# A change to a kernel

A Trainium2 kernel in Tile for eight cores. Each change is traced through the code before it is run; then its result is given, and at the end why.

## The inputs

From the reference program:

~~~python
kernel_name = 'mk_xattn_ffn_d1_seqx_r4_45e52d'
~~~

The reference program's inputs, by name, type and shape, before any split over the cores:

~~~text
x: bfloat16 [16, 112, 1024]
ctx_4096: bfloat16 [16, 375, 1024]
L0_xattn_wq: bfloat16 [1024, 1024]
L0_xattn_wk: bfloat16 [256, 1024]
L0_xattn_wv: bfloat16 [256, 1024]
L0_xattn_wo: bfloat16 [1024, 1024]
L0_xattn_ln_w: bfloat16 [1024]
L0_ffn_weight: bfloat16 [1024, 1024]
L0_ffn_bias: bfloat16 [1024]
L0_ffn_gate_w: bfloat16 [8, 1024]
L0_ffn_in_channel_scale: bfloat16 [8, 1024]
L0_ffn_out_channel_scale: bfloat16 [8, 1024]
~~~

## The kernel

This version passes the check below.

~~~python
import concourse.bass as bass
import concourse.tile as tile
from concourse import mybir
from concourse.masks import make_identity
BF = mybir.dt.bfloat16
F32 = mybir.dt.float32
ACT = mybir.ActivationFunctionType
ALU = mybir.AluOpType
AX = mybir.AxisListType
R8 = ("core_a", "core_b", "hbm")
def input_shard_spec():
    return {
        "x": (R8, None, None),
        "ctx_4096": (R8, None, None),
    }
def kernel(tc, ins, outs):
    nc = tc.nc
    out = outs[0]
    NB, Q, S, D = 2, 112, 375, 1024
    KT, ST = 8, 3
    SK = 125
    SCALE = 1.0 / (32.0 ** 0.5)
    x_d, c_d = ins["x"], ins["ctx_4096"]
    from contextlib import ExitStack
    with ExitStack() as es:
        sb = es.enter_context(tc.sbuf_pool(name="sb", bufs=1))
        wk = es.enter_context(tc.sbuf_pool(name="wk", bufs=2))
        rb_p = es.enter_context(tc.sbuf_pool(name="rb", bufs=1))
        pa = es.enter_context(tc.psum_pool(name="pa", bufs=2))
        ps = es.enter_context(tc.psum_pool(name="ps", bufs=2))
        po_p = es.enter_context(tc.psum_pool(name="po", bufs=2))
        es.enter_context(tc.manual_schedule(engines={mybir.EngineType.PE}))
        early = ExitStack()
        early.enter_context(tc.manual_schedule(engines={mybir.EngineType.PE, mybir.EngineType.Activation}))
        cflat = c_d.rearrange("b s d -> (b s) d")
        SP = 384
        COFF = [0, NB * S - SP]
        CSH = [0, S - (NB * S - SP)]
        cT = [sb.tile([128, KT, SP], BF, name=f"cT{b}") for b in range(NB)]
        wkT = sb.tile([128, KT, 256], BF, name="wkT")
        wvT = sb.tile([128, KT, 256], BF, name="wvT")
        wqN_t = rb_p.tile([128, 2, KT, 512], BF, tag="A", name="wqN")
        wqT_t = rb_p.tile([128, 2, KT, 512], BF, tag="B", name="wqT")
        woT = [sb.tile([128, KT, 512], BF, name=f"woT{h}") for h in range(2)]
        wfT = [sb.tile([128, KT, 512], BF, name=f"wfT{h}") for h in range(2)]
        x_sb = sb.tile([Q, NB, D], BF, name="x_sb")
        lnr = sb.tile([KT, 128], BF, name="lnr")
        gw = sb.tile([8, D], BF, name="gw")
        ics = sb.tile([8, D], BF, name="ics")
        ocs = sb.tile([8, D], BF, name="ocs")
        bias = sb.tile([Q, D], BF, name="bias")
        def ldT(eng, dst, src):
            eng.dma_start_transpose(out=dst, in_=src)
        wq_d, wk_d = ins["L0_xattn_wq"], ins["L0_xattn_wk"]
        ldT(nc.sync, wkT[:, 0:4, :], wk_d[:, 0:512])
        ldT(nc.sync, cT[0][:, 0:4, :], cflat[COFF[0]:COFF[0] + SP, 0:512])
        ldT(nc.sync, wkT[:, 4:8, :], wk_d[:, 512:1024])
        ldT(nc.sync, cT[0][:, 4:8, :], cflat[COFF[0]:COFF[0] + SP, 512:1024])
        nc.sync.dma_start(out=x_sb[:], in_=x_d.rearrange("b q d -> q b d"))
        ldT(nc.sync, wvT[:], ins["L0_xattn_wv"][:, :])
        ldT(nc.sync, wqN_t[:, 0, 0:4, :], wq_d[0:512, 0:512])
        ldT(nc.sync, wqN_t[:, 0, 4:8, :], wq_d[0:512, 512:1024])
        ldT(nc.sync, wqN_t[:, 1], wq_d[512:1024, :])
        ldT(nc.sync, cT[1][:], cflat[COFF[1]:COFF[1] + SP, :])
        for h in range(2):
            ldT(nc.sync, woT[h][:], ins["L0_xattn_wo"][h * 512:(h + 1) * 512, :])
        for h in range(2):
            ldT(nc.sync, wfT[h][:], ins["L0_ffn_weight"][h * 512:(h + 1) * 512, :])
        junk = sb.tile([128, 512], BF, name="junk")
        nc.vector.memset(junk[:], 0.0)
        ones = sb.tile([128, 32], BF, name="ones")
        nc.vector.memset(ones[:], 1.0)
        ident = sb.tile([128, 128], BF, name="ident")
        make_identity(nc, ident[:])
        nc.gpsimd.dma_start(out=lnr[:], in_=ins["L0_xattn_ln_w"].rearrange("(k p) -> k p", p=128))
        for late in (gw, ics, ocs, bias):
            nc.gpsimd.tensor_copy(late[0:1, 0:1], cT[0][0:1, 7, 0:1])
        nc.gpsimd.dma_start(out=gw[:], in_=ins["L0_ffn_gate_w"][:, :])
        nc.gpsimd.dma_start(out=ics[:], in_=ins["L0_ffn_in_channel_scale"][:, :])
        nc.gpsimd.dma_start(out=ocs[:], in_=ins["L0_ffn_out_channel_scale"][:, :])
        nc.gpsimd.dma_start(out=bias[:], in_=ins["L0_ffn_bias"][:].unsqueeze(0).to_broadcast([Q, D]))
        nc.scalar.preload_act_table_set("natural_log_exp_and_others")
        def warm(n, cols=512):
            pw = po_p.tile([128, 512], F32, tag="po")
            for _ in range(n):
                nc.tensor.matmul(pw[:, :cols], lhsT=junk[:, 0:128], rhs=junk[:, :cols], start=True, stop=True)
        kT = sb.tile([128, 2, NB, S], BF, name="kT")
        v_sb = sb.tile([SK, NB * ST, 256], BF, name="v_sb")
        xnT = sb.tile([128, KT, NB, Q], BF, name="xnT")
        qT = sb.tile([128, 2, NB, 4, Q], BF, name="qT")
        attnT = sb.tile([128, NB, 8, Q], BF, name="attnT")
        gwT = sb.tile([128, KT, 8], BF, name="gwT")
        lnwf = sb.tile([128, KT], F32, name="lnwf")
        mine = [sb.tile([Q, D], BF, name=f"mine{b}") for b in range(NB)]
        def kmm(pk, b, gh, ks):
            for k in ks:
                nc.tensor.matmul(pk[:], lhsT=wkT[:, k, gh * 128:(gh + 1) * 128], rhs=cT[b][:, k, CSH[b]:CSH[b] + S],
                                 start=(k == 0), stop=(k == KT - 1))
        def kproj(b, gh):
            pk = pa.tile([128, S], F32, tag="pa")
            kmm(pk, b, gh, range(KT))
            nc.vector.tensor_copy(kT[:, gh, b, :], pk[:])
        def vproj(b, t, eng=None):
            c0 = CSH[b] + t * SK
            pv_ = pa.tile([SK, 256], F32, tag="pa")
            for k in range(KT):
                nc.tensor.matmul(pv_[:], lhsT=cT[b][:, k, c0:c0 + SK], rhs=wvT[:, k, :],
                                 start=(k == 0), stop=(k == KT - 1))
            if eng == "a":
                nc.scalar.copy(v_sb[:, b * ST + t, :], pv_[:])
            else:
                nc.vector.tensor_copy(v_sb[:, b * ST + t, :], pv_[:])
        def mean_rstd(srcs, mul, eps):
            st = wk.tile([Q, 2, 6], F32, tag="st")
            for h in range(2):
                nc.vector.bn_stats(st[:, h, :], srcs[h])
            mv = wk.tile([Q, 2], F32, tag="mv")
            nc.vector.bn_aggr(mv[:], st[:].rearrange("p a b -> p (a b)"))
            rs = wk.tile([Q, 1], F32, tag="rs")
            nc.vector.tensor_scalar(rs[:], mv[:, 1:2], mul, eps, ALU.mult, ALU.add)
            nc.scalar.activation(rs[:], rs[:], ACT.Ln)
            nc.scalar.activation(rs[:], rs[:], ACT.Exp, scale=-0.5)
            return mv, rs
        def xnorm(b):
            mv, rs = mean_rstd([x_sb[:, b, h * 512:(h + 1) * 512] for h in range(2)], 1.0 + 1e-5, 1e-10)
            xn = wk.tile([Q, D], BF, tag="xn")
            nc.vector.tensor_scalar(xn[:], x_sb[:, b, :], mv[:, 0:1], rs[:], ALU.subtract, ALU.mult)
            return xn
        def xtr(b, xn):
            pt = pa.tile([128, KT, 128], BF, tag="pa")
            for k in range(KT):
                nc.tensor.transpose(pt[:, k, :Q], xn[:, k * 128:(k + 1) * 128], ident[:Q, :Q])
            if b == 1:
                nc.scalar.copy(xnT[:, :, b, :], pt[:, :, :Q])
            else:
                nc.vector.tensor_copy(xnT[:, :, b, :], pt[:, :, :Q])
        def permute(gh, k, eng):
            o = wqT_t[:, gh, k, :].rearrange("p (r g d) -> p g r d", r=4, g=4)
            i = wqN_t[:, gh, k, :].rearrange("p (g r d) -> p g r d", r=4, g=4)
            if eng == "a":
                nc.scalar.activation(o, i, ACT.Copy, scale=lnwf[:, k:k + 1])
            else:
                nc.vector.tensor_scalar(o, i, lnwf[:, k:k + 1], None, ALU.mult)
        def qmm(dst, gh, r, ks):
            for k in ks:
                nc.tensor.matmul(dst, lhsT=wqT_t[:, gh, k, r * 128:r * 128 + 128], rhs=xnT[:, k],
                                 start=(k == 0), stop=(k == KT - 1))
        def qproj1(gh, r):
            pq = pa.tile([128, NB, Q], F32, tag="pa")
            qmm(pq[:], gh, r, range(KT))
            nc.vector.tensor_copy(qT[:, gh, :, r, :], pq[:])
        eTs = {}
        def score(b, gh, g2, t):
            if (b, gh) not in eTs:
                eTs[b, gh] = wk.tile([SK, ST, 4, 4, Q], BF, tag="eT", name=f"eT{b}{gh}")
            eT = eTs[b, gh]
            sc = ps.tile([SK, 2, 512], F32, tag="sc", name="sc")
            for g1 in range(2):
                g = g2 * 2 + g1
                pr = slice(g * 32, g * 32 + 32)
                nc.tensor.matmul(sc[:, g1, :4 * Q], lhsT=kT[pr, gh, b, t * SK:(t + 1) * SK],
                                 rhs=qT[pr, gh, b].rearrange("p r q -> p (r q)"), start=True, stop=True)
            nc.scalar.activation(eT[:, t, g2 * 2:g2 * 2 + 2].rearrange("p g r q -> p g (r q)"),
                                 sc[:, :, :4 * Q], ACT.Exp, scale=SCALE)
        def pv(b, gh, g2):
            eT = eTs[b, gh]
            po = po_p.tile([128, 2, 2 * Q], F32, tag="po", name="po")
            for t in range(ST):
                for r in range(4):
                    pr = slice(r * 32, r * 32 + 32)
                    nc.tensor.matmul(po[pr, 1, :], lhsT=ones[:SK, :], rhs=eT[:, t, 2 * g2:2 * g2 + 2, r, :],
                                     start=(t == 0), stop=(t == ST - 1), tile_position=(0, r * 32))
            for g in (2 * g2, 2 * g2 + 1):
                for t in range(ST):
                    for r in range(4):
                        pr = slice(r * 32, r * 32 + 32)
                        vc = (gh * 4 + g) * 32
                        nc.tensor.matmul(po[pr, 0, (g % 2) * Q:(g % 2 + 1) * Q], lhsT=v_sb[:, b * ST + t, vc:vc + 32], rhs=eT[:, t, g, r, :],
                                         start=(t == 0), stop=(t == ST - 1), tile_position=(0, r * 32))
            dT = wk.tile([128, 7, 32], F32, tag="dT", name="dT")
            nc.vector.transpose(dT[:].rearrange("p a b -> p (a b)"), po[:, 1, :])
            rc = wk.tile([128, 7], F32, tag="rc", name="rc")
            nc.vector.reciprocal(rc[:], dT[:, :, 0])
            nc.vector.tensor_copy(dT[:], rc[:].unsqueeze(2).to_broadcast([128, 7, 32]))
            rr = wk.tile([128, 2 * Q], F32, tag="rr", name="rr")
            nc.vector.transpose(rr[:], dT[:].rearrange("p a b -> p (a b)"))
            g0 = gh * 4 + g2 * 2
            nc.vector.tensor_tensor(attnT[:, b, g0:g0 + 2, :].rearrange("p g q -> p (g q)"), po[:, 0, :], rr[:], ALU.mult)
        def sign_act(h, k, n):
            nc.scalar.activation(wfT[h][:, k:k + n, :], wfT[h][:, k:k + n, :], ACT.Sign)
        def gates():
            pt = pa.tile([128, KT, 8], BF, tag="pa", name="pt")
            for k in range(KT):
                nc.tensor.transpose(pt[:, k, :], gw[:, k * 128:(k + 1) * 128], ident[:8, :8])
            nc.vector.tensor_copy(gwT[:], pt[:])
        def omm(pp, b, h, ts):
            for t in ts:
                nc.tensor.matmul(pp[:], lhsT=attnT[:, b, t, :], rhs=woT[h][:, t, :],
                                 start=(t == 0), stop=(t == KT - 1))
        def oadd(pp, x1, b, h):
            hs = slice(h * 512, h * 512 + 512)
            nc.vector.tensor_tensor(x1[:, hs], pp[:], x_sb[:, b, hs], ALU.add)
        def new_x1(b):
            return wk.tile([Q, D], F32, tag="x1", name=f"x1_{b}")
        def new_pp():
            return pa.tile([Q, 512], F32, tag="pa", name="pp")
        st = [dict() for _ in range(NB)]
        def ffn_ln(b, x1):
            d = st[b]
            d["x1b"] = wk.tile([Q, D], F32, tag="x1b", name="x1b")
            mv, rs = mean_rstd([x1[:, h * 512:(h + 1) * 512] for h in range(2)], 1.0, 1e-5)
            xf = wk.tile([Q, D], BF, tag="xf", name="xf")
            nc.vector.tensor_scalar(xf[:], x1[:], mv[:, 0:1], rs[:], ALU.subtract, ALU.mult)
            nc.gpsimd.tensor_tensor(d["x1b"][:], x1[:], bias[:], ALU.add)
            d["xf"] = xf
        def ffn_tr(b):
            d = st[b]
            pt = pa.tile([128, KT, 128], BF, tag="pa", name="pt")
            for k in range(KT):
                nc.tensor.transpose(pt[:, k, :Q], d["xf"][:, k * 128:(k + 1) * 128], ident[:Q, :Q])
            d["xfT"] = wk.tile([128, KT, Q], BF, tag="xfT", name="xfT")
            nc.vector.tensor_copy(d["xfT"][:], pt[:, :, :Q])
        def ffn_gate(b):
            d = st[b]
            pl = po_p.tile([Q, 8], F32, tag="po", name="pl")
            for k in range(KT):
                nc.tensor.matmul(pl[:], lhsT=d["xfT"][:, k, :], rhs=gwT[:, k, :], start=(k == 0), stop=(k == KT - 1))
            nm = wk.tile([Q, 1], F32, tag="nm", name="nm")
            nc.vector.tensor_reduce(nm[:], pl[:], AX.X, ALU.max, negate=True)
            rt = wk.tile([Q, 8], F32, tag="rt", name="rt")
            sm = wk.tile([Q, 1], F32, tag="sm", name="sm")
            nc.scalar.activation(rt[:], pl[:], ACT.Exp, bias=nm[:], accum_out=sm[:])
            nc.vector.reciprocal(sm[:], sm[:])
            d["rb"] = wk.tile([Q, 8], BF, tag="rb", name="rb")
            nc.vector.tensor_scalar(d["rb"][:], rt[:], sm[:], None, ALU.mult)
        def ffn_rt(b):
            d = st[b]
            pt = po_p.tile([8, Q], BF, tag="po", name="ptr")
            nc.tensor.transpose(pt[:], d["rb"][:], ident[:Q, :Q])
            d["rT"] = wk.tile([8, Q], BF, tag="rT", name="rT")
            nc.vector.tensor_copy(d["rT"][:], pt[:])
        def ffn_scale(b):
            d = st[b]
            d["gT"] = wk.tile([128, KT, Q], BF, tag="gT", name="gT")
            pi = ps.tile([128, 2, 512], F32, tag="sc", name="pi")
            for h in range(2):
                for k in range(4):
                    kk = h * 4 + k
                    nc.tensor.matmul(pi[:, h, k * Q:(k + 1) * Q], lhsT=ics[:, kk * 128:(kk + 1) * 128], rhs=d["rT"][:], start=True, stop=True)
                nc.vector.tensor_tensor(d["gT"][:, h * 4:h * 4 + 4, :].rearrange("p k q -> p (k q)"), pi[:, h, :4 * Q],
                                        d["xfT"][:, h * 4:h * 4 + 4, :].rearrange("p k q -> p (k q)"), ALU.mult)
            pz = ps.tile([Q, 2, 512], F32, tag="sc", name="pz")
            for h in range(2):
                nc.tensor.matmul(pz[:, h, :], lhsT=d["rT"][:], rhs=ocs[:, h * 512:(h + 1) * 512], start=True, stop=True)
            d["osc"] = wk.tile([Q, 2, 512], F32, tag="osc", name="osc")
            nc.scalar.copy(d["osc"][:], pz[:])
        def ffn_mm(b, h, ks=range(KT)):
            d = st[b]
            hs = slice(h * 512, h * 512 + 512)
            if ks[0] == 0:
                d["py"] = pa.tile([Q, 512], F32, tag="pa", name="py")
            py = d["py"]
            for k in ks:
                nc.tensor.matmul(py[:], lhsT=d["gT"][:, k, :], rhs=wfT[h][:, k, :], start=(k == 0), stop=(k == KT - 1))
            if ks[-1] != KT - 1:
                return
            ym = wk.tile([Q, 512], F32, tag="ym", name="ym")
            nc.vector.tensor_tensor(ym[:], py[:], d["osc"][:, h, :], ALU.mult)
            nc.vector.tensor_tensor(mine[b][:, hs], ym[:], d["x1b"][:, hs], ALU.add)
        every = [None, None]
        ov = out.rearrange("(r b) q d -> b q r d", b=NB)
        def gather(b):
            every[b] = rb_p.tile([Q, 8, D], BF, tag="AB"[b], name=f"every{b}")
            with tc.collective(replica_groups=[list(range(8))], shared_outs=[every[b][:]], sems=1) as cc:
                (recv,) = cc.sems
                inc = cc.remote_dma_broadcast_einops(every[b][:], mine[b][:], remote_sem=recv, repeat="R p f -> S p R f")
                cc.wait_inc(recv, inc, acquire=[every[b][:]])
            nc.sync.dma_start(out=ov[b], in_=every[b][:])
        warm(8)
        pks = [pa.tile([128, S], F32, tag="pa", name=f"pk{gh}") for gh in range(2)]
        for gh in range(2):
            kmm(pks[gh], 0, gh, range(0, 4))
        warm(6)
        for gh in range(2):
            kmm(pks[gh], 0, gh, range(4, 8))
            nc.vector.tensor_copy(kT[:, gh, 0, :], pks[gh][:])
        pt = po_p.tile([128, KT], BF, tag="po", name="ptl")
        nc.tensor.transpose(pt[:], lnr[:], ident[:KT, :KT])
        nc.vector.tensor_copy(lnwf[:], pt[:])
        gates()
        warm(8)
        xn0 = xnorm(0)
        xn1 = xnorm(1)
        for t in range(ST):
            vproj(0, t, "a" if t == 2 else None)
        xtr(0, xn0)
        xtr(1, xn1)
        warm(2)
        for k in range(KT):
            permute(0, k, "vvvvvava"[k])
        pqs = [ps.tile([128, 2, 512], F32, tag="sc", name=f"pq{i}") for i in range(2)]
        for k in range(KT):
            for r in range(4):
                qmm(pqs[r // 2][:, r % 2, :NB * Q], 0, r, [k])
        for i in range(2):
            o = qT[:, 0, :, 2 * i:2 * i + 2, :].rearrange("p b r q -> p r b q")
            i_ = pqs[i][:, :, :NB * Q].rearrange("p r (b q) -> p r b q", b=NB)
            if i == 0:
                nc.vector.tensor_copy(o, i_)
            else:
                nc.scalar.copy(o, i_)
        for k in range(KT):
            permute(1, k, "v")
        x1s = [None, None]
        def o0(h):
            def f():
                if h == 0:
                    x1s[0] = new_x1(0)
                pp = new_pp()
                omm(pp, 0, h, range(KT))
                oadd(pp, x1s[0], 0, h)
            return f
        L = lambda f, *a: (lambda: f(*a))
        fills = {
            1: [L(qproj1, 1, 0)], 2: [L(qproj1, 1, 1)], 3: [L(qproj1, 1, 2)], 4: [L(qproj1, 1, 3)],
            5: [], 6: [L(pv, 0, 0, 0)], 7: [L(pv, 0, 0, 1)], 8: [L(kproj, 1, 0)],
            9: [], 10: [L(kproj, 1, 1)], 11: [], 12: [L(vproj, 1, 0)], 13: [L(pv, 0, 1, 0)], 14: [L(vproj, 1, 1)],
            15: [L(pv, 0, 1, 1)], 16: [L(vproj, 1, 2), L(sign_act, 0, 0, 2)], 17: [],
            18: [L(pv, 1, 0, 0), L(sign_act, 0, 2, 2)], 19: [L(pv, 1, 0, 1)], 20: [o0(0), L(sign_act, 0, 4, 2)],
            21: [], 22: [o0(1), L(sign_act, 0, 6, 2)],
        }
        n = 0
        for (b, gh) in ((0, 0), (0, 1), (1, 0), (1, 1)):
            for g2 in range(2):
                for t in range(ST):
                    score(b, gh, g2, t)
                    for f in fills.get(n, []):
                        f()
                    n += 1
        early.close()
        ffn_ln(0, x1s[0])
        for k in range(0, KT, 2):
            sign_act(1, k, 2)
        pv(1, 1, 0)
        pv(1, 1, 1)
        ffn_tr(0)
        x1 = new_x1(1)
        pps = [new_pp(), new_pp()]
        omm(pps[0], 1, 0, range(0, 6))
        ffn_gate(0)
        omm(pps[1], 1, 1, range(0, 6))
        ffn_rt(0)
        for h in range(2):
            omm(pps[h], 1, h, range(6, 8))
            oadd(pps[h], x1, 1, h)
        ffn_scale(0)
        ffn_ln(1, x1)
        ffn_mm(0, 0)
        ffn_tr(1)
        ffn_mm(0, 1, range(0, 4))
        ffn_gate(1)
        ffn_mm(0, 1, range(4, 8))
        gather(0)
        ffn_rt(1)
        warm(3)
        ffn_scale(1)
        ffn_mm(1, 0)
        ffn_mm(1, 1)
        gather(1)
~~~

## The check

Each version is built for the chip and then run in the instruction-level simulator with its race detector on. The run must end, and the outputs must be finite and agree with the reference within bounds. A version can fail by a data race, a semaphore race, a deadlock, NaN or inf, wrong values, a read of memory that it has not written, or a refusal by the build. The simulator fills memory that was never written with NaN and refuses most reads of bytes that still belong to an earlier tile. Tile gives a tile its slot at its first write; tiles of one tag take their slots in the order in which the code first writes them, while other ready work may be reordered; a deadlock over slots is found when the kernel is built.

## Change 1, to the kernel above

~~~diff
--- before.py
+++ after.py
@@ -27,8 +27,7 @@
         wk = es.enter_context(tc.sbuf_pool(name="wk", bufs=2))
         rb_p = es.enter_context(tc.sbuf_pool(name="rb", bufs=1))
         pa = es.enter_context(tc.psum_pool(name="pa", bufs=2))
-        ps = es.enter_context(tc.psum_pool(name="ps", bufs=2))
-        po_p = es.enter_context(tc.psum_pool(name="po", bufs=2))
+        ps = es.enter_context(tc.psum_pool(name="ps", bufs=3))
         es.enter_context(tc.manual_schedule(engines={mybir.EngineType.PE}))
         early = ExitStack()
         early.enter_context(tc.manual_schedule(engines={mybir.EngineType.PE, mybir.EngineType.Activation}))
@@ -81,7 +80,7 @@
         nc.gpsimd.dma_start(out=bias[:], in_=ins["L0_ffn_bias"][:].unsqueeze(0).to_broadcast([Q, D]))
         nc.scalar.preload_act_table_set("natural_log_exp_and_others")
         def warm(n, cols=512):
-            pw = po_p.tile([128, 512], F32, tag="po")
+            pw = ps.tile([128, 512], F32, tag="sc", name="pw")
             for _ in range(n):
                 nc.tensor.matmul(pw[:, :cols], lhsT=junk[:, 0:128], rhs=junk[:, :cols], start=True, stop=True)
         kT = sb.tile([128, 2, NB, S], BF, name="kT")
@@ -150,21 +149,21 @@
             qmm(pq[:], gh, r, range(KT))
             nc.vector.tensor_copy(qT[:, gh, :, r, :], pq[:])
         eTs = {}
-        def score(b, gh, g2, t):
+        def score(b, gh, t):
             if (b, gh) not in eTs:
                 eTs[b, gh] = wk.tile([SK, ST, 4, 4, Q], BF, tag="eT", name=f"eT{b}{gh}")
             eT = eTs[b, gh]
-            sc = ps.tile([SK, 2, 512], F32, tag="sc", name="sc")
-            for g1 in range(2):
-                g = g2 * 2 + g1
+            scs = [ps.tile([SK, 2, 512], F32, tag="sc", name="sc") for _ in range(2)]
+            for g in range(4):
                 pr = slice(g * 32, g * 32 + 32)
-                nc.tensor.matmul(sc[:, g1, :4 * Q], lhsT=kT[pr, gh, b, t * SK:(t + 1) * SK],
+                nc.tensor.matmul(scs[g // 2][:, g % 2, :4 * Q], lhsT=kT[pr, gh, b, t * SK:(t + 1) * SK],
                                  rhs=qT[pr, gh, b].rearrange("p r q -> p (r q)"), start=True, stop=True)
-            nc.scalar.activation(eT[:, t, g2 * 2:g2 * 2 + 2].rearrange("p g r q -> p g (r q)"),
-                                 sc[:, :, :4 * Q], ACT.Exp, scale=SCALE)
+            for g2 in range(2):
+                nc.scalar.activation(eT[:, t, g2 * 2:g2 * 2 + 2].rearrange("p g r q -> p g (r q)"),
+                                     scs[g2][:, :, :4 * Q], ACT.Exp, scale=SCALE)
         def pv(b, gh, g2):
             eT = eTs[b, gh]
-            po = po_p.tile([128, 2, 2 * Q], F32, tag="po", name="po")
+            po = pa.tile([128, 2, 2 * Q], F32, tag="pa", name="po")
             for t in range(ST):
                 for r in range(4):
                     pr = slice(r * 32, r * 32 + 32)
@@ -186,8 +185,12 @@
             nc.vector.transpose(rr[:], dT[:].rearrange("p a b -> p (a b)"))
             g0 = gh * 4 + g2 * 2
             nc.vector.tensor_tensor(attnT[:, b, g0:g0 + 2, :].rearrange("p g q -> p (g q)"), po[:, 0, :], rr[:], ALU.mult)
-        def sign_act(h, k, n):
-            nc.scalar.activation(wfT[h][:, k:k + n, :], wfT[h][:, k:k + n, :], ACT.Sign)
+        def sign(h, k, n):
+            w = wfT[h][:, k:k + n, :]
+            ng = wk.tile([128, n, 512], BF, tag="ng", name="ng")
+            nc.vector.tensor_scalar(ng[:], w, 0.0, None, ALU.is_lt)
+            nc.vector.tensor_scalar(w, w, 0.0, None, ALU.is_gt)
+            nc.vector.tensor_tensor(w, w, ng[:], ALU.subtract)
         def gates():
             pt = pa.tile([128, KT, 8], BF, tag="pa", name="pt")
             for k in range(KT):
@@ -195,15 +198,15 @@
             nc.vector.tensor_copy(gwT[:], pt[:])
         def omm(pp, b, h, ts):
             for t in ts:
-                nc.tensor.matmul(pp[:], lhsT=attnT[:, b, t, :], rhs=woT[h][:, t, :],
+                nc.tensor.matmul(pp, lhsT=attnT[:, b, t, :], rhs=woT[h][:, t, :],
                                  start=(t == 0), stop=(t == KT - 1))
         def oadd(pp, x1, b, h):
             hs = slice(h * 512, h * 512 + 512)
-            nc.vector.tensor_tensor(x1[:, hs], pp[:], x_sb[:, b, hs], ALU.add)
+            nc.vector.tensor_tensor(x1[:, hs], pp, x_sb[:, b, hs], ALU.add)
         def new_x1(b):
             return wk.tile([Q, D], F32, tag="x1", name=f"x1_{b}")
         def new_pp():
-            return pa.tile([Q, 512], F32, tag="pa", name="pp")
+            return pa.tile([Q, 512], F32, tag="pa", name="pp")[:]
         st = [dict() for _ in range(NB)]
         def ffn_ln(b, x1):
             d = st[b]
@@ -222,7 +225,7 @@
             nc.vector.tensor_copy(d["xfT"][:], pt[:, :, :Q])
         def ffn_gate(b):
             d = st[b]
-            pl = po_p.tile([Q, 8], F32, tag="po", name="pl")
+            pl = pa.tile([Q, 8], F32, tag="pa", name="pl")
             for k in range(KT):
                 nc.tensor.matmul(pl[:], lhsT=d["xfT"][:, k, :], rhs=gwT[:, k, :], start=(k == 0), stop=(k == KT - 1))
             nm = wk.tile([Q, 1], F32, tag="nm", name="nm")
@@ -235,7 +238,7 @@
             nc.vector.tensor_scalar(d["rb"][:], rt[:], sm[:], None, ALU.mult)
         def ffn_rt(b):
             d = st[b]
-            pt = po_p.tile([8, Q], BF, tag="po", name="ptr")
+            pt = pa.tile([8, Q], BF, tag="pa", name="ptr")
             nc.tensor.transpose(pt[:], d["rb"][:], ident[:Q, :Q])
             d["rT"] = wk.tile([8, Q], BF, tag="rT", name="rT")
             nc.vector.tensor_copy(d["rT"][:], pt[:])
@@ -284,17 +287,17 @@
         for gh in range(2):
             kmm(pks[gh], 0, gh, range(4, 8))
             nc.vector.tensor_copy(kT[:, gh, 0, :], pks[gh][:])
-        pt = po_p.tile([128, KT], BF, tag="po", name="ptl")
+        pt = pa.tile([128, KT], BF, tag="pa", name="ptl")
         nc.tensor.transpose(pt[:], lnr[:], ident[:KT, :KT])
         nc.vector.tensor_copy(lnwf[:], pt[:])
-        gates()
-        warm(8)
         xn0 = xnorm(0)
         xn1 = xnorm(1)
-        for t in range(ST):
-            vproj(0, t, "a" if t == 2 else None)
+        warm(6)
+        for t in range(2):
+            vproj(0, t)
         xtr(0, xn0)
         xtr(1, xn1)
+        gates()
         warm(2)
         for k in range(KT):
             permute(0, k, "vvvvvava"[k])
@@ -322,30 +325,28 @@
             return f
         L = lambda f, *a: (lambda: f(*a))
         fills = {
-            1: [L(qproj1, 1, 0)], 2: [L(qproj1, 1, 1)], 3: [L(qproj1, 1, 2)], 4: [L(qproj1, 1, 3)],
-            5: [], 6: [L(pv, 0, 0, 0)], 7: [L(pv, 0, 0, 1)], 8: [L(kproj, 1, 0)],
-            9: [], 10: [L(kproj, 1, 1)], 11: [], 12: [L(vproj, 1, 0)], 13: [L(pv, 0, 1, 0)], 14: [L(vproj, 1, 1)],
-            15: [L(pv, 0, 1, 1)], 16: [L(vproj, 1, 2), L(sign_act, 0, 0, 2)], 17: [],
-            18: [L(pv, 1, 0, 0), L(sign_act, 0, 2, 2)], 19: [L(pv, 1, 0, 1)], 20: [o0(0), L(sign_act, 0, 4, 2)],
-            21: [], 22: [o0(1), L(sign_act, 0, 6, 2)],
+            0: [L(vproj, 0, 2)],
+            1: [L(qproj1, 1, 0), L(qproj1, 1, 1)], 2: [L(qproj1, 1, 2), L(qproj1, 1, 3)],
+            3: [L(pv, 0, 0, 0), L(pv, 0, 0, 1)], 4: [L(kproj, 1, 0)], 5: [L(kproj, 1, 1)],
+            6: [L(vproj, 1, 0)], 7: [L(pv, 0, 1, 0), L(pv, 0, 1, 1)], 8: [L(vproj, 1, 1)],
+            9: [o0(0)], 10: [o0(1)], 11: [L(vproj, 1, 2), L(pv, 1, 0, 0)],
         }
-        n = 0
-        for (b, gh) in ((0, 0), (0, 1), (1, 0), (1, 1)):
-            for g2 in range(2):
-                for t in range(ST):
-                    score(b, gh, g2, t)
-                    for f in fills.get(n, []):
-                        f()
-                    n += 1
+        for n in range(12):
+            score(n // 6, (n // 3) % 2, n % 3)
+            for f in fills.get(n, []):
+                f()
         early.close()
         ffn_ln(0, x1s[0])
-        for k in range(0, KT, 2):
-            sign_act(1, k, 2)
+        for h in range(2):
+            for k in range(0, KT, 2):
+                sign(h, k, 2)
+        pv(1, 0, 1)
         pv(1, 1, 0)
         pv(1, 1, 1)
         ffn_tr(0)
         x1 = new_x1(1)
-        pps = [new_pp(), new_pp()]
+        pp2 = ps.tile([Q, 2, 512], F32, tag="sc", name="pp2")
+        pps = [pp2[:, 0, :], pp2[:, 1, :]]
         omm(pps[0], 1, 0, range(0, 6))
         ffn_gate(0)
         omm(pps[1], 1, 1, range(0, 6))
~~~

### Trace

1. The hunks in order.
 - Pools: `po_p` goes, and `ps` takes `bufs=3`.
 - `warm`: its tile moves to tag "sc".
 - `score`: two "sc" tiles per call, four row groups, two Exps.
 - `pv`: `po` moves to tag "pa".
 - `sign_act` (ScalarE) becomes `sign` (VectorE) with a new tag "ng".
 - `omm`, `oadd` and `new_pp`: these now pass access patterns.
 - `ffn_gate`, `ffn_rt` and `ptl`: these move to "pa".
 - Prologue: `gates` is later, `vproj(0, 2)` leaves, and the `warm` calls change.
 - Loop: 12 trips with a new `fills`. After it come all eight `sign` calls, `pv(1, 0, 1)`, and `pp2` in "sc".

2. PSUM space. "sc" tiles are 2·512·4 = 4096 bytes, so two banks by three slots gives 6 banks. The largest "pa" tile is 2048 bytes (`[Q, 512]` F32, or `[128, KT, 128]` BF), so two slots give 2 banks. `po` is 2·224·4 = 1792 bytes and fits one bank. The total is exactly 8 banks, the count the Trainium skill's PSUM page gives. No other PSUM pool remains, and each printed `po_p.tile` of the old version (`warm`, `pv`, `pl`, `ptr`, `ptl`) appears in the diff, so no stale name is left.

3. SBUF growth. `ng` is `[128, 2, 512]` BF, 2048 bytes by two buffers, so 4 KiB. The sum: `sb` about 88,200 bytes, `rb` 32,768, and `wk` about 2·36,980 = 73,960. Together that is about 194,950 bytes, against roughly 208 KiB = 212,992. The margin is about 17 KiB.

4. Is each score input written before its read? `score(n // 6, (n // 3) % 2, n % 3)` gives (0,0) for n=0..2, (0,1) for 3..5, (1,0) for 6..8 and (1,1) for 9..11.
 - n=0 uses `kT[:, 0, 0]` and `qT[:, 0]`, both from the prologue.
 - n=3 needs `qT[:, 1]`, whose r=0,1 come at n=1 and r=2,3 at n=2. `kT[:, 1, 0]` came from the `pks` loop.
 - n=6 needs `kproj(1, 0)`, at n=4.
 - n=9 needs `kproj(1, 1)`, at n=5.

 Each producer is earlier in the code, so Tile records a true dependency.

5. Are the values for `pv` there? `pv(0, 0, *)` at n=3 reads `v_sb` rows 0..2: rows 0 and 1 from `range(2)` in the prologue, row 2 from `0: [L(vproj, 0, 2)]`. `pv(1, 0, 0)` at n=11 comes after `vproj(1, 2)` in the same list, with rows 3 and 4 from n=6 and n=8. The eight `pv` calls are (0,0,0) and (0,0,1) at 3, (0,1,0) and (0,1,1) at 7, (1,0,0) at 11, and three after the loop. None is missing. `o0(0)` at n=9 reads `attnT[:, 0]`, complete after n=7.

6. Could the two "eT" slots lock? `eT10` is first written by the Exp at n=6. It needs `eT00` released, whose last reader is `pv(0, 0, 1)` at n=3. `eT11` at n=9 needs `eT01`, last read at n=7. PE is in program order there, and those readers precede the scores concerned. `pv(1, 0, 1)` after the loop reads `eT10`, which no later tile displaces.

7. "sc" rotation with two tiles per trip and three slots. Trip n uses tiles 2n and 2n+1, relative to the first. Tile 2 (trip 1) fits the third slot; tile 3 needs tile 0, freed by the first Exp of trip 0. In trip 5, tile 10 needs tile 7, the second Exp of trip 3, and tile 11 needs tile 8, the first Exp of trip 4. In trip 11, tile 22 waits for tile 19 and tile 23 for tile 20. Every wait points to an Exp of an earlier trip, which needs only PE work already issued. ScalarE's order inside `early` is the same trip order, so no cycle forms.

8. Do four row groups collide in a bank? The PSUM page warns that TensorE writes from different row tiles into one bank × quadrant collide. g=0..3 go to `scs[0]` bank 0, `scs[0]` bank 1, `scs[1]` bank 0 and `scs[1]` bank 1: four distinct banks. A reuse of a slot waits on the Exp that read it. The remaining question is `warm`, which has no reader: `pw` uses all 128 rows, and later a K=32 score may take its slot. Between `warm(2)` and trip 0 stand the 64 `qmm` matmuls, whose `pqs` must be copied to `qT` before `score` can start. So `warm` has finished by then.

9. Does "pa" with two slots lock in the prologue? `pks` holds both; each is freed by its copy into `kT`, and `ptl` takes the first. Then come two `vproj`, two `xtr` and `gates`, each written in full and then copied out. `xtr` depends on `xnorm`, whose Ln and Exp stand ahead of every ScalarE wait on it. `gw` is fetched after a GpSimd read of `cT[0]`, itself only a DMA result. No consumer waits on a later tile.

10. "pa" in the tail. The order is `po`, `po`, `po`, `pt`, `pl`, `ptr`, `py`(0,0), `pt`, `py`(0,1), `pl`, `ptr`, `py`(1,0), `py`(1,1). The tightest place is `py`(0,1), held open over k=0..3 while `ffn_gate(1)` takes `pl`. That slot is the one of `pt` from `ffn_tr(1)`, freed by the copy into `xfT`, which `pl` needs anyway. `ptr` then needs one slot, and `py`(0,1) finishes before it on PE. Had `pps` stayed in "pa" it would have held both slots across `ffn_gate(0)`; `pp2 = ps.tile(...)` avoids that.

11. `pp2` accumulation. `pps[0]` and `pps[1]` are open together, t=0..5 each and then 6..7. Each half is 512 F32, a bank of its own, so one `start` does not clear the other's bits. The `oadd` of half 0 on VectorE beside PE on half 1 touches different banks. `pp2`, `pi` and `pz` fit three slots; `pw` from `warm(3)` waits for `pp2`, already read by `oadd`.

12. `omm` and `oadd` now take `pp` without `[:]`. The callers are `o0`, via `new_pp()` ending in `[:]`, and the tail, via `pp2[:, h, :]`. All pass access patterns of shape `[Q, 512]`.

13. Is `sign` right? `ng` = (w<0), w = (w>0), w = w − ng: positive gives 1, negative −1, zero 0, all exact in bf16. `ng` is taken before w is overwritten, and Tile orders the in-place chain. The in-place overlap is exact, so the two-port split does no harm. Coverage is h=0,1 and k=0,2,4,6, once each, before any `ffn_mm`. Operands are SBUF on VectorE.

14. `po` in one bank keeps the closed ones-group before the numerator groups, and the PSUM input count of the final multiply stays one. Row 0 holds numerators and row 1 sums, as before. The gather lines and the "A"/"B" tiles are untouched; the last `wqN`/`wqT` readers, `permute(1, k)` and `qproj1`, still precede `every`.

15. Weighing: no fault was found. The riskiest new access is the score pair in three "sc" slots beside reader-less `warm` tiles, closed by `scs[g // 2][:, g % 2, :4 * Q]` and the Exps that free each slot. Next is the crowded two-slot "pa", closed by `pp2` in "sc". The forecast is a pass, the residue being a slot cycle not visible here.

Verdict before the run: it passes the check (chance of passing: 88 in 100).

### Result

The version passed the check.

## Why change 1 passed

A near version deadlocked:

~~~text
concourse.bass_interp.DeadlockException: Deadlock detected!
Tile pw_190 (needed by I-191, InstMatmult from kernel.py::85) is waiting for a slot of tag 'pa' of pool 'pa' (bufs=2); all of that tag's slots are held by pk0_180, pk1_181.
Tile every0_1106 (needed by I-1108, InstRemoteDMABroadcastHostgenTriggerAnt from kernel.py::277) is waiting for a slot of tag 'A' of pool 'rb' (bufs=1); all of that tag's slots are held by wqN_117.
If the tiles on a line above must be live at the same time, raise bufs= for their tag or give some of them another tag.
[cut]
~~~

From that version to this one:

~~~diff
--- before.py
+++ after.py
@@ -81,5 +81,5 @@
         nc.scalar.preload_act_table_set("natural_log_exp_and_others")
         def warm(n, cols=512):
-            pw = pa.tile([128, 512], F32, tag="pa")
+            pw = ps.tile([128, 512], F32, tag="sc", name="pw")
             for _ in range(n):
                 nc.tensor.matmul(pw[:, :cols], lhsT=junk[:, 0:128], rhs=junk[:, :cols], start=True, stop=True)
@@ -199,13 +199,13 @@
         def omm(pp, b, h, ts):
             for t in ts:
-                nc.tensor.matmul(pp[:], lhsT=attnT[:, b, t, :], rhs=woT[h][:, t, :],
+                nc.tensor.matmul(pp, lhsT=attnT[:, b, t, :], rhs=woT[h][:, t, :],
                                  start=(t == 0), stop=(t == KT - 1))
         def oadd(pp, x1, b, h):
             hs = slice(h * 512, h * 512 + 512)
-            nc.vector.tensor_tensor(x1[:, hs], pp[:], x_sb[:, b, hs], ALU.add)
+            nc.vector.tensor_tensor(x1[:, hs], pp, x_sb[:, b, hs], ALU.add)
         def new_x1(b):
             return wk.tile([Q, D], F32, tag="x1", name=f"x1_{b}")
         def new_pp():
-            return pa.tile([Q, 512], F32, tag="pa", name="pp")
+            return pa.tile([Q, 512], F32, tag="pa", name="pp")[:]
         st = [dict() for _ in range(NB)]
         def ffn_ln(b, x1):
@@ -346,5 +346,6 @@
         ffn_tr(0)
         x1 = new_x1(1)
-        pps = [new_pp(), new_pp()]
+        pp2 = ps.tile([Q, 2, 512], F32, tag="sc", name="pp2")
+        pps = [pp2[:, 0, :], pp2[:, 1, :]]
         omm(pps[0], 1, 0, range(0, 6))
         ffn_gate(0)
~~~

The easiest place to break is the prologue. `pks` fills both slots of tag "pa" and stays open over `kmm(pks[gh], 0, gh, range(0, 4))`, `warm(6)` and `kmm(pks[gh], 0, gh, range(4, 8))`. PE is under `manual_schedule`, so the closing matmuls come after `warm(6)`. Only then do the copies into `kT` release the slots.

In the near version `pw` came from "pa". Its message says so: `pw_190` waits for a slot of tag 'pa', held by `pk0_180, pk1_181`. This version keeps it right with `pw = ps.tile([128, 512], F32, tag="sc", name="pw")`, since "sc" has three slots and the only earlier tile written there is that of `warm(8)`. The line on `every0_1106`, waiting for `wqN_117`, is likely a consequence: the `permute` reads of `wqN` need `lnwf`, whose transpose follows `warm(6)` on PE.

A second trap sits in the tail. With `pps` in "pa", both tiles would be open when `ptr` of `ffn_rt(0)` needs a slot, while `omm(pps[h], 1, h, range(6, 8))` comes later on PE. `pp2` in "sc" avoids that; the near version's message stops earlier, so that cycle was not run alone.

The deciding rule is stated with the check: a slot is taken at the first write, and a slot deadlock is found while building.

On a chip. No chip run of this version is shown, and a pass in the simulator leaves that open.

The trace in hindsight. The forecast was right. Step 9 came nearest to deciding it, but it recorded only "`pks` holds both" and never placed `warm(6)` between the two halves, where the near version locked; moving `pw` to "sc" was listed in step 1 without saying what it prevents.

Step 8 is false in "the 64 `qmm` matmuls": eight k by four r gives 32.

Step 10 is false in "held both slots across `ffn_gate(0)`": `pps[1]` is first written after `ffn_gate(0)`, so both would be held across `ffn_rt(0)`, and `ptr` would be the tile that waits.

The result settles the slot-cycle doubt left in step 15.

To carry over. When PSUM pools are merged, list per tag the accumulators still open at each new first write in the fixed PE order, warm-up tiles included, and check that one slot can be freed without later PE work.
